# A change to a kernel

A Trainium2 kernel in raw Bass. Each change is traced through the code before it is run; then its result is given, and at the end why.

## The inputs

The reference program's inputs, by name, type and shape:

~~~text
x: float32 [625, 512]
src: int32 [20625]
dst: int32 [20625]
edge_type_2: int32 [20625]
L0_gnn_basis1: float32 [30, 512, 512]
L0_gnn_att1: float32 [2, 30]
L0_gnn_gate_w1: float32 [2, 512, 1]
L0_gnn_root1: float32 [512, 512]
L0_gnn_bias1: float32 [512]
L0_gnn_basis2: float32 [30, 512, 512]
L0_gnn_att2: float32 [2, 30]
L0_gnn_gate_w2: float32 [2, 512, 1]
L0_gnn_root2: float32 [512, 512]
L0_gnn_bias2: float32 [512]
L0_mix_W_qkv: float32 [512, 1536]
L0_mix_W_out: float32 [512, 512]
L0_mix_b_out: float32 [512]
L0_ffn_Wr: float32 [512, 8]
L0_ffn_br: float32 [8]
L0_ffn_W1: float32 [8, 512, 512]
L0_ffn_b1: float32 [8, 512]
L0_ffn_W2: float32 [8, 512, 512]
L0_ffn_b2: float32 [8, 512]
L1_gnn_W1: float32 [512, 128]
L1_gnn_b1: float32 [128]
L1_gnn_a1s: float32 [128]
L1_gnn_a1d: float32 [128]
L1_gnn_Wsk1: float32 [512, 128]
L1_gnn_bsk1: float32 [128]
L1_gnn_g1: float32 [128]
L1_gnn_be1: float32 [128]
L1_gnn_Wh1: float32 [16, 128, 512]
L1_gnn_bh1: float32 [16, 512]
L1_gnn_Wh2: float32 [16, 512, 128]
L1_gnn_bh2: float32 [16, 128]
L1_gnn_Wsk2: float32 [128, 1024]
L1_gnn_bsk2: float32 [1024]
L1_gnn_W2: float32 [128, 1024]
L1_gnn_b2: float32 [1024]
L1_gnn_a2s: float32 [1024]
L1_gnn_a2d: float32 [1024]
L1_gnn_g2: float32 [1024]
L1_gnn_be2: float32 [1024]
L1_gnn_Wsk3: float32 [1024, 512]
L1_gnn_bsk3: float32 [512]
L1_gnn_W3: float32 [1024, 512]
L1_gnn_b3: float32 [512]
L1_gnn_a3s: float32 [512]
L1_gnn_a3d: float32 [512]
L1_gnn_g3: float32 [512]
L1_gnn_be3: float32 [512]
L1_mix_Wq: float32 [512, 512]
L1_mix_Wkv: float32 [1024, 512]
L1_ffn_Wg: float32 [512, 8]
L1_ffn_W1: float32 [8, 512, 128]
L1_ffn_b1: float32 [8, 128]
L1_ffn_W2: float32 [8, 128, 512]
L1_ffn_b2: float32 [8, 512]
~~~

## The kernel

This version passes the check below. Parts that the changes do not touch are left out, as marked.

~~~python
from contextlib import ExitStack
import concourse.bass as bass
from concourse import mybir
ALU = mybir.AluOpType
ACT = mybir.ActivationFunctionType
AX_X = mybir.AxisListType.X
F32 = mybir.dt.float32
FR = mybir.dt.float32r
F16 = mybir.dt.float16
I32 = mybir.dt.int32
U32 = mybir.dt.uint32
P = 125
NT = 5
N = 625
ET = 165
SEGS = [(t, min(t + n, 165)) for k in range(0, 165, 22) for t, n in ((k, 8), (k + 8, 8), (k + 16, 6)) if t < 165]
KEY = 5760.0
MAGIC = 12582912.0
BIG = -1e30
PIECES = []
for _b in range(NT):
    _a = _b * N
# ... lines 23 to 26 left out
WIDE = ((0, 512), (512, N))
class Queue:
    def __init__(self, sem):
        self.sem, self.n, self.ops, self.seen, self.open = sem, 0, [], {}, []
    def __call__(self, fn, *after, inc=True):
        waits = []
        for s, v in after:
            if self.seen.get(id(s), 0) < v:
                self.seen[id(s)] = v
                waits.append((s, v))
        self.ops.append((waits, fn, inc))
        if inc:
            self.n += 1
        return (self.sem, self.n)
    def begin(self, reg, least):
        self.open.append((reg, least, self.n, self.ops, dict(self.seen)))
        self.ops = []
    def end(self):
        reg, least, n0, outer, seen = self.open.pop()
        body, self.ops, self.seen = self.ops, outer, seen
        self.ops.append((reg, least, n0, self.n - n0, body))
# ... lines 48 to 63 left out
def build(nc, A, out):
    ctx = ExitStack()
    with ctx:
        def sb(name, shape, dt=F32):
            return ctx.enter_context(nc.sbuf_tensor(name, shape, dt))
        def sem(name):
            return ctx.enter_context(nc.semaphore(name))
        PS = ctx.enter_context(nc.psum_tensor("PS", [128, 4096], F32))
        X = sb("X", [128, NT, 512])
# ... lines 73 to 110 left out
        AR = nc.alloc_sbuf_tensor_at("AR", [128, 48320], F32, offset=arena)
        def fr(name, off, *dims, p=128):
            return nc.alloc_sbuf_tensor_at(name, [p, *dims], FR, offset=arena + 4 * off)
        def f32(v):
            return v.bitcast(F32)
        def ar(off, *dims, p=128):
            n = 1
            for d in dims:
                n *= d
            v = AR[0:p, off:off + n]
            if len(dims) == 1:
                return v
            names = "abcdefgh"[:len(dims)]
            return v.rearrange("p (%s) -> p %s" % (" ".join(names), " ".join(names)),
                               **{k: d for k, d in zip(names, dims)})
        oXN, oXT, oG, oZ, oW1, oW2, oR2, oRING, oA, oOT, oR1, oWO, oB = (
            0, 2560, 5120, 10240, 15440, 19536, 23632, 25680, 31824, 33872, 36400, 38448, 40496)
        oD = (42048, 45184)
        Dp = [ar(o, NT, N + 1) for o in oD]
        D0, D1 = (d[:, :, 0:N] for d in Dp)
        s_pe, s_v, s_s, s_g = sem("s_pe"), sem("s_v"), sem("s_s"), sem("s_g")
        T, V, S, G = Queue(s_pe), Queue(s_v), Queue(s_s), Queue(s_g)
        Y = Queue(None)
        ve, se, ge, te, ye = nc.vector, nc.scalar, nc.gpsimd, nc.tensor, nc.sync
        all_loads = []
        def load(name, dst, src, *after):
            s = sem("d_" + name)
            def go(d=dst, r=src, s=s):
                ye.dma_start(d, r).then_inc(s, 16)
            Y(go, *after, inc=False)
            all_loads.append((s, 16))
            return (s, 16)
        slot_free = [[], [], [], []]
        slot_at = [0]
        held = set()
        def take():
            while slot_at[0] in held:
                slot_at[0] = (slot_at[0] + 1) % 4
            i = slot_at[0]
            slot_at[0] = (i + 1) % 4
            return i
        def sl(i, a, b, p=128):
            return PS[0:p, i * 1024 + a:i * 1024 + b]
        def mm(o, l, r, start, stop, *after, inc=False):
            return T(lambda: te.matmul(o, l, r, start=start, stop=stop), *after, inc=inc)
        def chain(o, pairs, *after):
            n = len(pairs)
            for i, pr in enumerate(pairs):
                t = mm(o, pr[0], pr[1], i == 0, i == n - 1, *(after if i == 0 else ()), *pr[2:], inc=(i == n - 1))
            return t
        def wide(i, pairs, *after):
            for a, b in WIDE:
                t = chain(sl(i, a, b), [(pr[0], pr[1][:, a:b], *pr[2:]) for pr in pairs], *after)
            return t
        def ts(o, i, s1, s2, op0, op1=None, *after, q=None):
            q = q or V
            e = ge if q is G else ve
            if op1 is None:
                return q(lambda: e.tensor_scalar(o, i, s1, None, op0), *after)
            return q(lambda: e.tensor_scalar(o, i, s1, s2, op0, op1), *after)
        def tt(o, a, b, op, *after, q=None):
            q = q or V
            e = ge if q is G else ve
            return q(lambda: e.tensor_tensor(o, a, b, op), *after)
        def stt(o, a, s, b, op0, op1, *after):
            return V(lambda: ve.scalar_tensor_tensor(out=o, in0=a, scalar=s, in1=b, op0=op0, op1=op1), *after)
        def ttr(o, a, b, init, op0, op1, acc, *after):
            return V(lambda: ve.tensor_tensor_reduce(out=o, in0=a, in1=b, scale=1.0, scalar=init, op0=op0, op1=op1,
                                                     accum_out=acc), *after)
        def vcopy(o, i, *after):
            return V(lambda: ve.tensor_copy(o, i), *after)
        def act(o, i, f, *after, bias=0.0, scale=1.0):
            if f == ACT.Copy:
                return S(lambda: se.activation(o, i, f, scale=scale), *after)
            return S(lambda: se.activation(o, i, f, bias=bias, scale=scale), *after)
        def evac(k, o, i, *after):
            return vcopy(o, i, *after) if k % 2 else act(o, i, ACT.Copy, *after)
        def col(v, c):
            return v[:, c * P:(c + 1) * P]
# ... lines 190 to 209 left out
        def load_basis():
            l, g = groups[loaded[0]]
            r = loaded[0] % 4
            loaded[0] += 1
            def go(l=l, g=g, r=r):
                ye.dma_start(ring[:, r, :, :], basis[l][:, g // 4, g % 4, :, :]).then_inc(s_ring[r], 16)
            Y(go, *([ring_done[r]] if ring_done[r] else []), inc=False)
            ring_n[r] += 16
            ring_tok[(l, g)] = (s_ring[r], ring_n[r])
# ... lines 219 to 245 left out
        def ln_stats(src, F, c, *after):
            n = max(1, F // 512)
            w = min(F, 512)
            for j in range(n):
                t = V(lambda c=c, j=j: ve.bn_stats(st[0:P, c, 6 * j:6 * j + 6], src[0:P, c, j * w:(j + 1) * w]),
                      *(after if j == 0 else ()))
            t = V(lambda c=c: ve.bn_aggr(mv[0:P, c, :], st[0:P, c, 0:6 * n]), t)
            return act(sd[0:P, c:c + 1], mv[0:P, c, 1:2], ACT.Sqrt, t, t_eps, bias=eps[0:P, :])
        def ln_scale(src, dst, c, t):
            t = V(lambda c=c: ve.reciprocal(rs[0:P, c:c + 1], sd[0:P, c:c + 1]), t)
            return ts(dst[0:P, c, :], src[0:P, c, :], mv[0:P, c, 0:1], rs[0:P, c:c + 1], ALU.subtract, ALU.mult, t)
        def ln_rows(src, dst, F, per):
            outs = []
            t = None
            for c in range(NT):
                n = ln_stats(src, F, c, *per[c])
                if c:
                    outs.append(ln_scale(src, dst, c - 1, t))
                t = n
            return outs + [ln_scale(src, dst, NT - 1, t)]
        def ln_affine_lrelu(y, F, g, be, c, *after):
            t = ln_stats(y, F, c, *after)
            t = V(lambda c=c: ve.reciprocal(rs[0:P, c:c + 1], sd[0:P, c:c + 1]), t)
            v = y[0:P, c, :]
            t = stt(v, v, mv[0:P, c, 0:1], g[0][0:P, :], ALU.subtract, ALU.mult, t, g[1])
            t = stt(v, v, rs[0:P, c:c + 1], be[0][0:P, :], ALU.mult, ALU.add, t, be[1])
            return stt(v, v, 0.2, v, ALU.mult, ALU.max, t)
        def transposes(src, c, nk, dstT, *after, k0=0, e=None):
            i = take()
            for k in range(nk):
                t = T(lambda k=k: te.transpose(sl(i, k * P, (k + 1) * P), src[0:P, c, (k0 + k) * 128:(k0 + k + 1) * 128],
                                               ident[0:P, 0:P]), *(list(after) + slot_free[i] + [t_id] if k == 0 else []),
                      inc=(k == nk - 1))
            t = evac(c if e is None else e, dstT[:, k0:k0 + nk, c * P:(c + 1) * P],
                     sl(i, 0, nk * P).rearrange("p (k n) -> p k n", k=nk), t)
            slot_free[i] = [t]
            return t
        XN = ar(oXN, NT, 512)
        XT = ar(oXT, 4, N)
        def gates(lay, c, t_in):
            i = take()
            t = chain(sl(i, 0, 2, P), [(XT[:, k, c * P:(c + 1) * P], gw[:, lay, k, :]) for k in range(4)],
                      t_in, t_gw, *slot_free[i])
            t = act(gate[0:P, c, :], sl(i, 0, 2, P), ACT.Sigmoid, t)
            slot_free[i] = [t]
            return t
        t_xn = ln_rows(X, XN, 512, [[t_x]] * NT)
        t_xt = [transposes(XN, c, 4, XT, t_xn[c]) for c in range(NT)]
        t_gate = [gates(0, c, t_xt[c]) for c in range(NT)]
        base = sc[0:120, 0:2, 0:4]
        def build_A(lay):
            for r in range(2):
                t = ts(Am[:, lay, 28 + 32 * r:32 + 32 * r], dmask[0:120, r, :], att[0:120, lay, r:r + 1], None, ALU.mult,
                       None, t_att, t_dm, t_am0)
            return t
        t_A = [build_A(0), build_A(1)]
        W = [ar(oW1, 2, 4, 512), ar(oW2, 2, 4, 512)]
        w_tok = [[], []]
        def combos(n, o, *after):
            l, g, q, e = n // 128, n // 4 % 32, n % 2, n // 2 % 2
            u = 2 * (g % 4) + e
            r = n // 4 % 4
            t = mm(o[64 * q:64 * q + 64, :], Am[:, l, 28 - 4 * u:92 - 4 * u], ring[:, r, q, e * 512:e * 512 + 512],
                   u == 0, u == 7, ring_tok[(l, g)], t_A[l], *(after if u == 0 else ()), inc=(n % 4 == 3))
            if n % 4 == 3:
                ring_done[r] = t
                if loaded[0] < 64:
                    load_basis()
            return t
        def combo_out(l, tg, o, t, *after):
            r_ = []
            for q in range(2):
                for r in range(2):
                    p = 64 * (tg % 2) + 32 * q
                    i = 64 * q + 32 * r
                    r_.append(act(W[l][p:p + 32, r, tg // 2, :], o[i:i + 32, :], ACT.Copy, t, *after))
            w_tok[l] += r_
            return r_
# ... lines 324 to 329 left out
        NS = len(SEGS)
# ... lines 331 to 334 left out
        tw = tt(ind, ge_[:, 0:NT, :], ge_[:, 1:NT + 1, :], ALU.subtract, tw)
        cs0, cs1 = take(), take()
        for i, b0, b1 in ((cs0, 0, 3), (cs1, 3, 5)):
            tw2 = T(lambda i=i, b0=b0, b1=b1: te.matmul(
# ... lines 339 to 347 left out
        slot_free[cs0] = slot_free[cs1] = [t_fl]
# ... lines 349 to 351 left out
        CB = PS[:, 3584:4096]
# ... lines 353 to 358 left out
        def units(n):
            for _ in range(n):
                u = unit[0]
                if u == 256:
                    return
                l, tg, q = u // 128, u % 128 // 16, u % 16
                tk = combos(u, CB, *unit[1])
                if q == 15:
                    unit[1] = combo_out(l, tg, CB, tk)
                unit[0] += 1
        def one_hots(g):
            u, v = SEGS[g]
            r = []
            for t in range(u, v):
                o = oh[g % 2 * 8 + t - u]
                ts(ar(o, 320, p=P).bitcast(F16)[:, 0:N], iota[0:P, :], ef[:, 0, t:t + 1], ef[:, 2, t:t + 1],
                   ALU.is_equal, ALU.mult, t_io, *t_e, *seg_done[g % 2])
                x = ts(ar(o + 320, 320, p=P).bitcast(F16)[:, 0:N], iota[0:P, :], ef[:, 1, t:t + 1], None, ALU.is_equal)
            return x
# ... lines 378 to 394 left out
                def block_mm(b=b, g=g, u=u, v=v):
                    with te.If_ne(regs[b], 0):
                        for t in range(u, v):
                            o = oh[g % 2 * 8 + t - u]
                            for blk, p0, p1 in PIECES:
                                if blk == b:
                                    te.matmul(PS[0:P, p0:p1], ar(o + 320, 320, p=P).bitcast(F16)[:, b * P:(b + 1) * P],
                                              ar(o, 320, p=P).bitcast(F16)[:, p0 - b * N:p1 - b * N],
                                              start=False, stop=False, skip_group_check=True)
# ... lines 404 to 439 left out
        def root1(c, o, *after):
            mm(o, ones[0:1, 0:P], bias1, True, False, t_b1, t_ones, *t_r1, t_xt[c], *after)
            for k, a, b, w in R1:
                mm(o[:, a:b], XT[:, k, c * P:(c + 1) * P], w, False, False)
        R2 = ar(oR2, 4, 512)
        t_r2 = load("r2", R2, A["L0_gnn_root2"].rearrange("(k p) n -> p k n", p=128), *ring_done)
        def root2(c, o, *after):
            mm(o, ones[0:2, 0:P], bias2, True, False, t_b2, t_b3, t_r2, t_xt[c], *after)
            for k in range(4):
                mm(o, XT[:, k, c * P:(c + 1) * P], R2[:, k, :], False, False)
        held.update((0, 1))
        bank = [PS[0:P, 512 * c:512 * c + 512] for c in range(4)]
        for c in (0, 1):
            root1(c, bank[c], t_flush[0], t_flush[1])
        i = take()
        tw = T(lambda i=i: te.matmul(sl(i, 0, 10, 1), ones[0:P, 0:1], sm[0:P, 3, 0:2, 0:5], start=True, stop=True),
               t_many, t_ones, *slot_free[i])
# ... lines 457 to 459 left out
        t_adj_end = list(t_flush) + list(d0_tok) + list(d1_tok) + list(t_cbs)
        Wqkv = ar(oRING, 4, 1536)
        t_wqkv = load("wqkv", Wqkv, A["L0_mix_W_qkv"].rearrange("(k p) n -> p k n", p=128), *ring_done)
        def phi(o, i, tmpb, t, *after):
            a = ts(tmpb, i, 0.0, None, ALU.min, None, t, *after)
            b = act(tmpb, tmpb, ACT.Exp, a)
            return stt(o, i, 0.0, tmpb, ALU.max, ALU.add, b)
        def mix(got, Wq, Wk, Wv, vscale, oq, ot, okv, okr, t_w, t_in, *after):
            qT = ar(oq, 4, N)
            tb = [ar(ot + 625 * i, 625) for i in range(2)]
            KV = ar(okv, 4, 128)
            KS = ar(okv + 512, 4, 128)
# ... lines 472 to 476 left out
            for m in range(4):
                i = take()
                t = wide(i, [(Wq[:, k, m * 128:(m + 1) * 128], XT[:, k, :]) for k in range(4)], t_w, *t_in, *slot_free[i])
                t = phi(qT[:, m, :], sl(i, 0, N), tb[m % 2], t, *after, *tfree[m % 2])
                tfree[m % 2] = [t]
# ... lines 482 to 484 left out
            for c in range(NT):
                i = take()
                for j, Wx in enumerate((Wk, Wv)):
                    t = chain(sl(i, 512 * j, 512 * j + 512, P), [(XT[:, k, c * P:(c + 1) * P], Wx(k)) for k in range(4)],
                              *slot_free[i])
                b = act(vr[0:P, c, :, 0:128], sl(i, 512, 1024, P).rearrange("p (m e) -> p m e", m=4), ACT.Copy, t, *after,
                        scale=vscale)
                a = phi(kr[0:P, c, :], sl(i, 0, 512, P), tb[c % 2][0:P, 0:512], t, *after, *tfree[c % 2])
# ... lines 493 to 498 left out
            for m in range(4):
                if m % 2 == 0:
                    i = take()
                o = sl(i, m % 2 * 512, m % 2 * 512 + 129)
                t = chain(o, [(kr[0:P, c, m * 128:(m + 1) * 128], vr[0:P, c, m, 0:129]) for c in range(NT)],
                          t1, *tkv, *slot_free[i])
                a = vcopy(KV[0:64, m, 0:64], o[0:64, 0:64], t, tz)
# ... lines 506 to 512 left out
        GXh = fr("GXh", oG, 2, NT, 8, 16, 4, p=P)
        GXl = [fr("GXl%d" % i, o, 2, NT, 8, 16, 4, p=P) for i, o in enumerate((oOT, oRING))]
        ZT = ar(oZ, 2, 4, N)
        Dr = [fr("Dr%d" % i, oD[i], NT, N + 1) for i in range(2)]
        exact = {q: ctx.enter_context(e.register("exact_%d" % k)) for k, (q, e) in enumerate(((T, te), (S, se)))}
        def gx_rows(lay, r, src, c, t_g, after_h, after_l):
            i = src[0:P, c, :].rearrange("p (j v t) -> p j v t", j=4, v=8)
            h, l = (x[0:P, r, c, :, :, :].rearrange("p v t j -> p j v t") for x in (GXh, GXl[lay]))
            a = S(lambda: se.activation(h, i, ACT.Copy, scale=gate[0:P, c, r:r + 1]), t_g, *after_h)
            return [a, stt(l, i, gate[0:P, c, r:r + 1], f32(h), ALU.mult, ALU.subtract, a, t_g, *after_l)]
        def z_unit(i, lay, r, kc, *after):
# ... lines 524 to 540 left out
        def z_mul(lay, t_gx, *after):
            tz = []
            for r in range(2):
                for kc in range(4):
                    i = take()
                    t = z_unit(i, lay, r, kc, *t_gx[r], *t_D[r], *slot_free[i])
                    t = evac(kc, ZT[:, r, kc, :], sl(i, 198, 198 + N), t, *after)
                    slot_free[i] = [t]
                    tz.append(t)
            return tz
        t_gx, t_D = [], []
        for r in range(2):
# ... lines 553 to 565 left out
            for b in range(NT):
                t_D[r].append(act(Dr[r][0:P, b, :], Dp[r][0:P, b, :], ACT.Copy, (d0_tok, d1_tok)[r][b], t_pad))
            S.end()
        t_z = z_mul(0, t_gx, *t_adj_end)
# ... lines 570 to 572 left out
        def layer1(c):
            if c < 4:
                i, o = c // 2, bank[c]
            else:
                i = take()
                o = sl(i, 0, 512, P)
                root1(c, o, *slot_free[i])
# ... lines 580 to 589 left out
        def turn1(c):
            t_xt[c] = transposes(XN, c, 4, XT, t_relu[c])
        def gate1(c):
            t_gate[c] = gates(1, c, t_xt[c])
            for r in range(2):
                t_gx2[r] += gx_rows(1, r, XN, c, t_gate[c], [*t_z, *tkv], [*t_z, *tkv, *tq])
        got = []
        for n, _ in enumerate(mix(got, Wqkv[:, :, 0:512], lambda k: Wqkv[:, k, 512:1024], lambda k: Wqkv[:, k, 1024:1536], 1.0,
                     oOT, oOT + 2500, oRING + 5120, 5060, t_wqkv, t_xt, *t_z, *t_adj_end)):
            if n == 8:
                layer1(0)
        qT, KV, KS, tq, tkv, tb, tfree = got
        OT = ar(oOT + 3750, 4, N)
        t_ot = []
        def mix_out(m):
            i, j = take(), take()
            wide(i, [(KV[:, m, :], qT[:, m, :])], *tkv, *tq, *slot_free[i])
            t = wide(j, [(KS[:, m, :], qT[:, m, :])], *slot_free[j])
            a = ts(tb[m % 2], sl(j, 0, N), 1e-6, None, ALU.add, None, t, *tfree[0], *tfree[1])
            b = V(lambda z=tb[m % 2]: ve.reciprocal(z, z), a)
            t = tt(OT[:, m, :], sl(i, 0, N), tb[m % 2], ALU.mult, b)
            tfree[m % 2] = [t]
            slot_free[i] = slot_free[j] = [t]
            t_ot.append(t)
# ... lines 614 to 630 left out
        WO = ar(oW1 + 2048, 4, 512)
        t_wo = load("wo", WO, A["L0_mix_W_out"].rearrange("(k p) n -> p k n", p=128), *t_lay1)
        t_z2 = z_mul(1, t_gx2, *t_lay1)
        C, MN = D0, D1
# ... lines 635 to 640 left out
        def logits(i, c, wx, br, *after):
            pairs = [(XT[:, k, c * P:(c + 1) * P], wx[:, k, :]) for k in range(4)]
            if br is not None:
                pairs.append((ones[0:1, 0:P], br))
            return chain(sl(i, 512 + 8 * c, 520 + 8 * c, P), pairs, *after, t_xt[c])
        lg = take()
        lg_free = list(slot_free[lg])
        def turn2(c):
            t_xt[c] = transposes(XN, c, 4, XT, t_xn[c], t_l2[c])
        t_l2, t_xn = [], []
        for c in range(NT):
            if c < 4:
                i, o = c // 2, bank[c]
            else:
                i = take()
                o = sl(i, 0, 512, P)
                root2(c, o, *slot_free[i])
# ... lines 658 to 661 left out
            for k in range(4):
                t = mm(o, OT[:, k, cs], WO[:, k, :], False, k == 3, t_wo, *t_ot, inc=k == 3)
            t_l2.append(t)
            t = tt(X[0:P, c, :], X[0:P, c, :], o, ALU.add, t, *t_xn)
            if c in (1, 3, 4):
                slot_free[i] = [t]
                held.discard(i)
            t = ln_stats(X, 512, c, t)
            t_xn.append(ln_scale(X, XN, c, t))
# ... lines 671 to 680 left out
        t_lg8 = t
        exp_off = [oW1, oRING, oG, oW2]
        exp_free = [t_l2, t_z2, t_z2, t_l2]
        exp_tok = {}
        def load_expert(e):
            s = e % 4
            w1 = ar(exp_off[s], 4, 512)
            w2 = ar(exp_off[s] + 2048, 4, 512)
            a = load("e1_%d" % e, w1, A["L0_ffn_W1"][e].rearrange("(k p) n -> p k n", p=128), *exp_free[s])
            b = load("e2_%d" % e, w2, A["L0_ffn_W2"][e].rearrange("(k p) n -> p k n", p=128), *exp_free[s])
            exp_tok[e] = (w1, w2, a, b)
# ... lines 692 to 695 left out
        XH, XL = fr("XH", oZ, NT, 512, p=P), fr("XL", oZ + 2560, NT, 512, p=P)
        t_spl = []
        for c in range(NT):
            a = act(XH[:, c, :], XN[0:P, c, :], ACT.Copy, t_xn[c], *t_l2)
            t_spl.append(tt(XL[:, c, :], XN[0:P, c, :], f32(XH[:, c, :]), ALU.subtract, a, q=G))
        def softmax8(i, t):
            L = sl(i, 512, 552, P).rearrange("p (c e) -> p c e", e=8)
# ... lines 703 to 713 left out
        t = softmax8(lg, t_lg8)
        t_lg = [t]
        for c in range(NT):
            ti = V(lambda c=c: ve.max_index(smi[0:P, c, :], sm[0:P, 3, c, :], sm[0:P, 2, c, :]), t)
        t = vcopy(sc[0:P, 3, :], smi[0:P, :, 0], ti)
        for c in range(NT):
            t_m = ts(sm[0:P, 5, c, :], iota8[0:P, :], sc[0:P, 3, c:c + 1], None, ALU.is_equal, None, t, t_i8)
        M = sm[0:P, 5, :, :]
        EM = sm[0:P, 4, :, :]
        t_em = [ts(EM[:, 0, :], M[:, 0, :], 0.0, None, ALU.mult, None, t_m)]
        for c in range(1, NT):
            t_em.append(tt(EM[:, c, :], EM[:, c - 1, :], M[:, c - 1, :], ALU.add, t_em[-1], t_m))
        i = 3
        t = chain(sl(i, 0, 40, P), [(tri[0:P, :], M.rearrange("p c e -> p (c e)"), t_m),
                                    (ones[0:P, 0:P], EM.rearrange("p c e -> p (c e)"), t_em[-1])], t_tri, t_ones, *slot_free[i])
        t2 = chain(sl(i, 512, 520, 1), [(ones[0:P, 0:1], EM[:, NT - 1, :]), (ones[0:P, 0:1], M[:, NT - 1, :])])
        MT = ar(oB, N, p=8)
        for c in range(NT):
            tm_ = T(lambda c=c: te.transpose(PS[0:8, 2560 + c * P:2560 + c * P + P] if c < 4 else PS[0:8, 2048:2048 + P],
                                             M[:, c, :], ident[0:P, 0:P]), t_m, *slot_free[2], inc=(c == NT - 1))
        t_cnt = vcopy(icnt[:, :], sl(i, 512, 520, 1), t2)
        t = tt(sm[0:P, 0, :, :], sl(i, 0, 40, P).rearrange("p (c e) -> p c e", e=8), M, ALU.mult, t)
        slot_free[i] = [t]
        t = V(lambda: ve.tensor_reduce(sc[0:P, 4, :], sm[0:P, 0, :, :], AX_X, ALU.add), t)
        t_key = stt(key[0:P, :], sc[0:P, 3, :], 1024.0, sc[0:P, 4, :], ALU.mult, ALU.add, t)
        t_MT = [act(MT[:, 0:500], PS[0:8, 2560:3060], ACT.Copy, tm_, *t_l2),
                act(MT[:, 500:N], PS[0:8, 2048:2048 + P], ACT.Copy, tm_, *t_l2)]
        t_acc = list(t_xn)
        dgk = ar(oRING + 4096 + 1280, NT, P, p=P)
        for c in range(NT):
            td = ts(dgk[:, c, :], ident[0:P, 0:P], key[0:P, c:c + 1], None, ALU.mult, None, t_key, *t_l2)
        i = 3
        for c in range(NT):
            for a, b in ([(c * P, (c + 1) * P)] if c < 4 else [(500, 512), (512, 625)]):
                t_dk = mm(sl(i, a, b), ones[0:P, :], dgk[:, c, a - c * P:b - c * P], True, True, td, *slot_free[i],
                          inc=(b == N))
        krow = ar(oG + 4096, N)
        t_kr = vcopy(krow, sl(i, 0, N), t_dk, *t_l2)
        slot_free[i] = [t_kr]
        Sx = [fr("Sx%d" % q, oRING + 4096 + 640 * q, NT, 128, p=P) for q in range(3)]
        PTx = [fr("PTx%d" % q, oR2 + 640 * q, N) for q in range(3)]
        xs = [ar(oXN + 512 * q, 4, 128) for q in range(3)]
        h1 = [ar(oXN + 1536 + 512 * q, 4, 128) for q in range(2)]
        ysh = [fr("ysh%d" % q, oXT + 1024 * q, 512) for q in range(2)]
        ysl = [fr("ysl%d" % q, oXT + 1024 * q + 512, 512) for q in range(2)]
        BG, BH, BY = PS[:, 2560:3072], PS[:, 3072:3584], PS[:, 3584:4096]
        t_all = [x for f in slot_free for x in f] + t_MT
        S_free, PT_free, xs_free, h1_free, ys_free = [[t_dk]] * 3, [[]] * 3, [[]] * 3, [[]] * 2, [[]] * 2
        g_free, h_free, y_free = list(t_all), list(t_all), list(t_all)
        after0 = [t_kr, t_pc, *t_l2, *t_spl, *t_lg]
        def sel(q, e, j):
            for c in range(NT):
                a = ts(Sx[q][:, c, :], iota[0:P, 0:128], float(1024 * e + j), key[0:P, c:c + 1], ALU.add, ALU.is_equal,
                       *after0, *S_free[q])
            return a
        def selT(q, e, j):
            return ts(PTx[q][:, :], krow, float(1024 * e + j), pcol[:, 0:1], ALU.subtract, ALU.is_equal, *after0,
                      *PT_free[q])
        def gather(q, tS):
            for k in range(4):
                for c in range(NT):
                    for w, x in enumerate((XH, XL)):
                        t = T(lambda k=k, c=c, x=x: te.matmul(
                            BG[:, k * 128:(k + 1) * 128], x[:, c, k * 128:(k + 1) * 128], Sx[q][:, c, :],
                            start=(c == 0 and x is XH), stop=(c == NT - 1 and x is XL)),
                            tS, *t_spl, *g_free, inc=(k == 3 and c == NT - 1 and w == 1))
            S_free[q] = [t]
            a = act(xs[q][:, :, :].rearrange("p k s -> p (k s)"), BG, ACT.Copy, t, *xs_free[q])
            g_free[:] = [a]
            return a
        def up(e, q, hq, t_in):
            w1 = exp_tok[e][0]
            for f in range(4):
                t = chain(BH[:, f * 128:(f + 1) * 128], [(w1[:, k, f * 128:(f + 1) * 128], xs[q][:, k, :]) for k in range(4)],
                          t_in, exp_tok[e][2], *h_free)
            xs_free[q] = [t]
            return t
        def relu(e, hq, t):
            for f in range(4):
                a = ts(h1[hq][:, f, :], BH[:, f * 128:(f + 1) * 128], fb1[:, e, f:f + 1], 0.0, ALU.add, ALU.max, t, t_fb1,
                       *h1_free[hq])
            h_free[:] = [a]
            return a
        def down(e, hq, yq, t_in):
            w2 = exp_tok[e][1]
            t = chain(BY, [(h1[hq][:, f, :], w2[:, f, :]) for f in range(4)], t_in, exp_tok[e][3], *y_free)
            h1_free[hq] = [t]
            a = act(ysh[yq][:, :], BY, ACT.Copy, t, *ys_free[yq], *after0)
            b = tt(ysl[yq][:, :], BY, f32(ysh[yq][:, :]), ALU.subtract, a)
            y_free[:] = [b]
            return t, b
        def back(pq, yq, t_in):
            for c in range(NT):
                for w, y in enumerate((ysh, ysl)):
                    t = T(lambda c=c, y=y, w=w: te.matmul(
                        PS[0:P, 512 * c:512 * c + 512], PTx[pq][:, c * P:(c + 1) * P], y[yq][:, :],
                        start=False, stop=False, skip_group_check=True), *t_in,
                        inc=(c == NT - 1 and w == 1))
            PT_free[pq] = [t]
            ys_free[yq] = [t]
            return t
        nreg = {q: ctx.enter_context(e.register("rows_%d" % k)) for k, (q, e) in enumerate(((T, te), (V, ve), (S, se)))}
        for c in range(NT):
            T(lambda c=c: te.matmul(PS[0:P, 512 * c:512 * c + 512], MT[:, c * P:(c + 1) * P], fb2, start=True,
                                    stop=False, skip_group_check=True), *t_MT, t_fb2, *slot_free[0], *slot_free[1], inc=False)
        t_xs = gather(0, sel(0, 0, 0))
        t_back = None
        for e in range(8):
            q = e % 2
            if e < 7:
                tS = sel((e + 1) % 2, e + 1, 0)
            tP = selT(q, e, 0)
            th = up(e, q, 0, t_xs)
            if e < 7:
                t_xs = gather((e + 1) % 2, tS)
            tr = relu(e, 0, th)
            tw, ty = down(e, 0, q, tr)
            if e:
                tb_ = back((e - 1) % 2, (e - 1) % 2, t_back)
            t_back = (tP, ty)
            for qq, en in ((T, te), (V, ve), (S, se)):
                qq(lambda en=en, r=nreg[qq], e=e: en.reg_load(r, icnt[0:1, e:e + 1]), t_cnt, inc=False)
            for j in range(128, N, 128):
                for qq in (T, V, S):
                    qq.begin(nreg[qq], j + 1)
                tS2 = sel(2, e, j)
                tP2 = selT(2, e, j)
                a = gather(2, tS2)
                a = up(e, 2, 1, a)
                a = relu(e, 1, a)
                tw, ty2 = down(e, 1, (q + 1) % 2, a)
                tb_ = back(2, (q + 1) % 2, (tP2, ty2))
            for j in range(128, N, 128):
                for qq in (T, V, S):
                    qq.end()
            exp_free[e % 4] = [tw]
            if e + 4 < 8:
                load_expert(e + 4)
        tb_ = back(1, 1, t_back)
        t_ffn = tb_
        t_xn, t_xt = [], []
        for i in range(4):
            slot_free[i] = [*g_free, *h_free, *y_free, tb_]
        slot_at[0] = 3
        def turn3(c):
            t_xt.append(transposes(XN, c, 4, XT, t_xn[c], t_ffn, e=0))
        for c in range(NT):
            t_acc[c] = stt(X[0:P, c, :], PS[0:P, 512 * c:512 * c + 512], sm[0:P, 3, c, 0:1], X[0:P, c, :], ALU.mult, ALU.add,
                           tb_, t_acc[c])
            slot_free[c // 2] = [t_acc[c]] + slot_free[c // 2]
            n = ln_stats(X, 512, c, t_acc[c])
            if c:
                t_xn.append(ln_scale(X, XN, c - 1, t_st))
                turn3(c - 1)
            t_st = n
        t_xn.append(ln_scale(X, XN, NT - 1, t_st))
        turn3(NT - 1)
        oWH, oW1C, oSG, oXA, oBV, oPT, oHM, oTM, oE = 31824, 40016, 40016, 41284, 15440, 22112, oRING, 25304, 28432
        WC = ar(oW1C, 2, 4, 128)
        Wq1 = ar(oWH + 2048, 4, 512)
        Wkv1 = ar(oWH + 4096, 4, 1024)
        s_wh = [sem("wh%d" % i) for i in range(4)]
        wh_free = [list(t_l2) + [t_cb2]] * 4
        wh = []
        def load_heads(g):
            s = g % 4
            a = ar(oWH + 2048 * s, 2, 512)
            b = ar(oWH + 2048 * s + 1024, 2, 4, 128)
            def go1(g=g, a=a, s=s):
                ye.dma_start(a, A["L1_gnn_Wh1"][2 * g:2 * g + 2].rearrange("h p n -> p h n")).then_inc(s_wh[s], 16)
            Y(go1, *wh_free[s], inc=False)
            for j in range(2):
                def go2(g=g, b=b, s=s, j=j):
                    ye.dma_start(b[:, j, :, :], A["L1_gnn_Wh2"][2 * g + j].rearrange("(k p) n -> p k n", p=128)).then_inc(s_wh[s], 16)
                Y(go2, inc=False)
            wh.append((a, b, (s_wh[s], 48 * (g // 4 + 1))))
        t_mq = load("mq", Wq1, A["WqT"].rearrange("(k p) n -> p k n", p=128), *t_l2, t_cb2)
        t_mkv = load("mkv", Wkv1, A["WkvT"].rearrange("(k p) n -> p k n", p=128), *t_l2, t_cb2)
        load_heads(0)
        t_wc1 = load("wc1", WC[:, 0, :, :], A["L1_gnn_W1"].rearrange("(k p) n -> p k n", p=128), *t_l2, t_MT[1], t_ffn)
        t_wc2 = load("wc2", WC[:, 1, :, :], A["L1_gnn_Wsk1"].rearrange("(k p) n -> p k n", p=128), *t_l2, t_MT[1], t_ffn)
        bv, t_bv = {}, {}
        o_ = oBV
        for nm, F in (("a1s", 128), ("a1d", 128), ("g1", 128), ("be1", 128), ("a2s", 1024), ("a2d", 1024), ("g2", 1024),
                      ("be2", 1024), ("a3s", 512), ("a3d", 512), ("g3", 512), ("be3", 512)):
            bv[nm] = ar(o_, F)
            t_bv[nm] = load(nm, bv[nm], A["L1_gnn_" + nm].rearrange("(a n) -> a n", a=1).to_broadcast([128, F]), t_ffn)
            o_ += F
        bb1 = ar(41912, 128, p=2)
        t_bb1 = [load("bb1a", bb1[0:1, :], A["L1_gnn_b1"].rearrange("(a n) -> a n", a=1), t_ffn),
                 load("bb1b", bb1[1:2, :], A["L1_gnn_bsk1"].rearrange("(a n) -> a n", a=1), t_ffn)]
        h1r = ar(oXN, NT, 128)
        t_h = []
        def rows1(c):
            i = take()
            t = chain(sl(i, 0, 128, P), [(XT[:, k, c * P:(c + 1) * P], WC[:, 0, k, :]) for k in range(4)], t_wc1, t_xt[c],
                      *slot_free[i])
            t = act(h1r[0:P, c, :], sl(i, 0, 128, P), ACT.Copy, t, *t_xt[0:2])
            slot_free[i] = [t]
            t_h.append(t)
        for c in range(NT):
            rows1(c)
        PT = ar(oPT, NT, N)
        tM = ar(oTM, NT, N)
        E = ar(oE, NT, N)
        wab = [None, ar(oPT, 4, 128), ar(31640, 1, 128), ar(oSG, 8, 128)]
        def score_weights(l, Wk, K, scr, t_w, *after):
            t = None
            for k in range(K):
                for j, a in enumerate(("a%ds" % l, "a%dd" % l)):
                    t = ttr(scr, Wk(k), bv[a], 0.0, ALU.mult, ALU.add, wa[:, j, k:k + 1], *t_w, t_bv[a], *after,
                            *([t] if t else []))
            for k in range(K):
                t2 = ts(wab[l][:, k, :], ones[:, :], wa[:, 0, k:k + 1], None, ALU.mult, None, t, t_ones, *after)
            return t2
        def scores(l, xT, K, t_wa, *after):
            i, j = take(), take()
            t = wide(i, [(wab[l][:, k, :], xT[:, k, :]) for k in range(K)], t_wa, *after, *slot_free[i])
            for c in range(NT):
                t2 = chain(sl(j, c, c + 1, P), [(xT[:, k, c * P:(c + 1) * P], wa[:, 1, k:k + 1]) for k in range(K)],
                           *slot_free[j])
            for c in range(NT):
                m = ttr(tM[0:P, c, :], sl(i, 0, N, P), MN[0:P, c, :], -3e38, ALU.add, ALU.max, sc[0:P, 2, c:c + 1], t,
                        t_c[c], *after)
            slot_free[i] = [m]
            d = vcopy(sc[0:P, 1, :], sl(j, 0, NT, P), t2)
            slot_free[j] = [d]
            m = tt(sc[0:P, 3, :], sc[0:P, 2, :], sc[0:P, 1, :], ALU.add, m, d)
            m = stt(sc[0:P, 4, :], sc[0:P, 3, :], 0.2, sc[0:P, 3, :], ALU.mult, ALU.max, m)
            m = tt(sc[0:P, 5, :], sc[0:P, 1, :], sc[0:P, 4, :], ALU.subtract, m)
            m = stt(sc[0:P, 6, :], sc[0:P, 1, :], 0.2, sc[0:P, 4, :], ALU.mult, ALU.subtract, m)
            return m, t
        def numerators(c, t):
            a = act(E[0:P, c, :], tM[0:P, c, :], ACT.Exp, t, bias=sc[0:P, 5, c:c + 1])
            b = act(tM[0:P, c, :], tM[0:P, c, :], ACT.Exp, bias=sc[0:P, 6, c:c + 1], scale=0.2)
            x = tt(E[0:P, c, :], E[0:P, c, :], tM[0:P, c, :], ALU.max, a, b)
            x = ttr(E[0:P, c, :], E[0:P, c, :], C[0:P, c, :], 0.0, ALU.mult, ALU.add, sc[0:P, 7, c:c + 1], x)
            x = V(lambda c=c: ve.reciprocal(sc[0:P, 8, c:c + 1], sc[0:P, 7, c:c + 1]), x)
            return ts(tM[0:P, c, 0:P], ident[0:P, 0:P], sc[0:P, 8, c:c + 1], None, ALU.mult, None, x)
        def coefs(c, x, t_s):
            i = take()
            for s in range(NT):
                y = mm(sl(i, s * 128, s * 128 + P, P), E[0:P, c, s * P:(s + 1) * P], tM[0:P, c, 0:P], True, True, x,
                       *slot_free[i], inc=(s == NT - 1))
            y = evac(c, PT[0:P, :, c * P:(c + 1) * P],
                     sl(i, 0, 640, P).rearrange("p (s d) -> p s d", s=NT)[:, :, 0:P], y, t_s)
            slot_free[i] = [y]
            return y
        x1r = ar(oXN + 640, NT, 128)
        x1T = ar(oXN + 1280, 1, N)
        acc = ar(oXN + 1920, 625)
        got = []
        steps = mix(got, Wq1, lambda k: Wkv1[:, k, 0:512], lambda k: Wkv1[:, k, 512:1024], 1.0 / N,
                    oG, oG + 2500, oG + 3750, oZ, t_mq, t_xt + [t_mkv], t_ffn)
        t_wa = score_weights(1, lambda k: WC[:, 0, k, :], 4, E[:, 0, 0:128], [t_wc1], t_ffn)
        t_nm = []
        t_sc, t_s = scores(1, XT, 4, t_wa, t_ffn, *t_xt)
        for c in range(NT):
            t_nm.append(numerators(c, t_sc))
            if c < 4:
                next(steps)
        t_pt = []
        for c in range(NT):
            t_pt.append(coefs(c, t_nm[c], t_s))
            next(steps)
        t_mw = slot_free[(slot_at[0] + 3) % 4]
        for q in range(1, 4):
            wh_free[q] = list(t_mw)
            load_heads(q)
        tl = []
        for c in range(NT):
            i = take()
            cs = slice(c * P, (c + 1) * P)
            t = chain(sl(i, 0, 128, P), [(PT[0:P, s, cs], h1r[0:P, s, :]) for s in range(NT)]
                      + [(XT[:, k, cs], WC[:, 1, k, :]) for k in range(4)] + [(ones[0:2, 0:P], bb1)],
                      *t_pt, *t_h, t_wc2, *t_bb1, *slot_free[i])
            t_agg1 = t
            t = act(x1r[0:P, c, :], sl(i, 0, 128, P), ACT.Copy, t)
            slot_free[i] = [t]
            tl.append(ln_affine_lrelu(x1r, 128, (bv["g1"], t_bv["g1"]), (bv["be1"], t_bv["be1"]), c, t))
        for _ in steps:
            pass
        qT, KV, KS, tq, tkv, tb, tfree = got
        t_x1T = [transposes(x1r, c, 1, x1T, tl[c]) for c in range(NT)]
        W2C = ar(oXT, 2048)
        t_w2c = [load("w2c", W2C[:, 0:1024], A["L1_gnn_W2"], t_agg1),
                 load("w2d", W2C[:, 1024:2048], A["L1_gnn_Wsk2"], t_agg1)]
        bb2 = ar(oXN, 1024, p=2)
        t_bb2 = [load("bb2a", bb2[0:1, :], A["L1_gnn_b2"].rearrange("(a n) -> a n", a=1), *t_x1T, t_agg1),
                 load("bb2b", bb2[1:2, :], A["L1_gnn_bsk2"].rearrange("(a n) -> a n", a=1), *t_x1T, t_agg1)]
        NP = N + 1
        x1h, x1l = fr("x1h", oPT, NP), fr("x1l", oPT + 632, NP)
        HMh = [fr("HMh%d" % i, (oTM, oG)[i], 4, NP) for i in range(2)]
        HMl = [fr("HMl%d" % i, (oTM, oG)[i] + 4 * NP, 4, NP) for i in range(2)]
        tmp = [ar(o, NP) for o in (oPT + 1264, oPT + 1904, oTM + 8 * NP, oTM + 8 * NP + 640)]
        wsp = [[fr("wh%s%d" % (x, q), oZ + 1024 + 1024 * (2 * q + i), 1024) for i, x in enumerate("hl")] for q in range(2)]
        sg = [ar(oSG + 640 * i, 625) for i in range(2)]
        hm_free = [[*t_pt, t_agg1], None]
        sg_free = [[t_agg1], [t_agg1]]
        ws_free = [[tkv, tkv] for _ in range(2)]
        tmp_free = [[*t_pt, t_agg1] for _ in range(4)]
        t_pad = [act(v, zer[:, 0:1], ACT.Copy, t_zer, t_agg1) for v in (x1h[:, N:NP], x1l[:, N:NP])]
        t = act(x1h[:, 0:N], x1T[:, 0, :], ACT.Copy, *t_x1T, t_agg1)
        t_x1s = tt(x1l[:, 0:N], x1T[:, 0, :], f32(x1h[:, 0:N]), ALU.subtract, t, *t_x1T)
        def split_weights(h, k):
            w = wh[h // 2]
            q = h % 2
            hi, lo = wsp[q]
            v = w[1][:, q, :, :].rearrange("p k n -> p (k n)") if k else w[0][:, q, :]
            ks = slice(512 * k, 512 * k + 512)
            a = act(hi[:, ks], v, ACT.Copy, w[2], *ws_free[q][k])
            b = tt(lo[:, ks], v, f32(hi[:, ks]), ALU.subtract, a, w[2], *ws_free[q][k], q=G)
            if q and k:
# ... lines 1027 to 1030 left out
        def thrice(i, trios, *after):
            for a, b in ((0, 314), (314, NP)):
                t = chain(sl(i, 198 + a, 198 + b), [(l, r[:, a:b]) for lh, ll, rh, rl in trios for l, r in ((lh, rh), (lh, rl), (ll, rh))],
                          *after)
            return t
        def head_first(h, tw):
# ... lines 1037 to 1041 left out
            def relu_(f):
                i = take()
                fs = slice(f * 128, (f + 1) * 128)
                t = thrice(i, [(hi[:, fs], lo[:, fs], x1h, x1l)], tw, t_x1s, *t_pad, *slot_free[i])
                if f >= 2:
                    t = ts(tmp[f], sl(i, 198, 824), bh1[:, h, f:f + 1], 0.0, ALU.add, ALU.max, t, t_bh1, *tmp_free[f])
                else:
                    t = act(tmp[f], sl(i, 198, 824), ACT.Relu, t, t_bh1, *tmp_free[f], bias=bh1[:, h, f:f + 1])
                slot_free[i] = [t]
                tr[f] = t
            def hi_(f):
                hs[f] = act(HMh[q][:, f, :], tmp[f], ACT.Copy, tr[f], *hm_free[q])
            def lo_(f):
                b = tt(HMl[q][:, f, :], tmp[f], f32(HMh[q][:, f, :]), ALU.subtract, hs[f], tr[f], *hm_free[q])
                tmp_free[f] = [b]
                th.extend([hs[f], b])
# ... lines 1058 to 1062 left out
        def head_second(h, th):
            q = h % 2
            hi, lo = wsp[q]
            i = take()
            ks = [slice(512 + k * 128, 640 + k * 128) for k in range(4)]
            t = thrice(i, [(hi[:, ks[k]], lo[:, ks[k]], HMh[q][:, k, :], HMl[q][:, k, :]) for k in range(4)], *th, *slot_free[i])
# ... lines 1069 to 1078 left out
        for c in range(NT):
            i = take()
            cs = slice(c * P, (c + 1) * P)
            for m in range(4):
# ... lines 1083 to 1097 left out
        for h in range(17):
# ... lines 1099 to 1109 left out
            tw[1] = ts2
        x1a = ar(oXA, N)
        t_xa = stt(x1a, acc, 1.0 / 16.0, x1T[:, 0, :], ALU.mult, ALU.mult, t_ac)
        t_head = [*hm_free[0], *hm_free[1], t_ac]
        W3C = ar(oWH, 2, 8, 512)
        t_w3 = [load("w3c", W3C[:, 0, :, :], A["L1_gnn_W3"].rearrange("(k p) n -> p k n", p=128), *t_head),
                load("w3d", W3C[:, 1, :, :], A["L1_gnn_Wsk3"].rearrange("(k p) n -> p k n", p=128), *t_head)]
# ... lines 1117 to 1119 left out
        t_sc, t_s = scores(2, x1a.unsqueeze(1), 1, t_wa, t_xa, *t_head)
        t_h, t_nm = [], []
        for c in range(NT):
            i = take()
            for j in range(2):
                t = chain(sl(i, 512 * j, 512 * j + 512, P), [(x1a[:, c * P:(c + 1) * P], W2C[:, 512 * j:512 * j + 512])],
                          t_xa, *t_w2c, *slot_free[i])
            t_nm.append(numerators(c, t_sc))
            t = act(h2r[0:P, c, :], sl(i, 0, 1024, P), ACT.Copy, t, *t_xm)
            slot_free[i] = [t]
            t_h.append(t)
        t_pt = [coefs(c, t_nm[c], t_s) for c in range(NT)]
        t_wa = score_weights(3, lambda k: W3C[:, 0, k, :], 8, E[:, 0, 0:512], t_w3, *t_pt, *sg_free[0], *sg_free[1])
        tl = []
        for c in range(NT):
            i = take()
            cs = slice(c * P, (c + 1) * P)
            for j in range(2):
                js = slice(512 * j, 512 * j + 512)
                t = chain(sl(i, 512 * j, 512 * j + 512, P), [(PT[0:P, s, cs], h2r[0:P, s, js]) for s in range(NT)]
                          + [(x1a[:, cs], W2C[:, 1024 + 512 * j:1536 + 512 * j]), (ones[0:2, 0:P], bb2[:, js])],
                          *t_pt, *t_h, *t_bb2, *slot_free[i])
            t_agg2 = t
            t = act(x2r[0:P, c, :], sl(i, 0, 1024, P), ACT.Copy, t, *t_xm)
            slot_free[i] = [t]
            tl.append(ln_affine_lrelu(x2r, 1024, (bv["g2"], t_bv["g2"]), (bv["be2"], t_bv["be2"]), c, t))
# ... lines 1146 to 1152 left out
        t_sc, t_s = scores(3, x2T, 8, t_wa, *t_x2T, t_agg2)
        t_h, t_nm = [], []
        for c in range(NT):
            i = take()
            t = chain(sl(i, 0, 512, P), [(x2T[:, k, c * P:(c + 1) * P], W3C[:, 0, k, :]) for k in range(8)], *t_w3, *t_x2T,
                      *slot_free[i])
            t_h3 = t
            t_nm.append(numerators(c, t_sc))
            t = act(h3r[0:P, c, :], sl(i, 0, 512, P), ACT.Copy, t, *t_x2T)
            slot_free[i] = [t]
            t_h.append(t)
        t_pt = [coefs(c, t_nm[c], t_s) for c in range(NT)]
        t_bb3 = [load("bb3a", bb3[0:1, :], A["L1_gnn_b3"].rearrange("(a n) -> a n", a=1), t_agg2),
                 load("bb3b", bb3[1:2, :], A["L1_gnn_bsk3"].rearrange("(a n) -> a n", a=1), t_agg2)]
        EW1 = ar(oRING, 4, 8, 128)
        EW2 = ar(oWH, 8, 512)
        t_ew = [load("ew1_%d" % k, EW1[:, k, :, :], A["L1_ffn_W1"][:, k * 128:(k + 1) * 128, :].rearrange("e p f -> p e f"),
                     *t_pt) for k in range(4)]
# ... lines 1171 to 1173 left out
        XT = ar(oBV, 4, N)
        t_x3, t_xn, t_xt = [], [], []
        lg = take()
        lg_free = list(slot_free[lg])
        for c in range(NT):
            i = take()
            if i == lg:
                i = take()
            cs = slice(c * P, (c + 1) * P)
            t = chain(sl(i, 0, 512, P), [(PT[0:P, s, cs], h3r[0:P, s, :]) for s in range(NT)]
                      + [(x2T[:, k, cs], W3C[:, 1, k, :]) for k in range(8)] + [(ones[0:2, 0:P], bb3)],
                      *t_pt, *t_h, *t_bb3, *slot_free[i])
            t_agg3 = t
            t = act(x3r[0:P, c, :], sl(i, 0, 512, P), ACT.Copy, t, *t_x2T)
            slot_free[i] = [t]
            if c:
                t_xt.append(transposes(XN, c - 1, 4, XT, t_xn[c - 1], t_wa))
            if c > 1:
                t_lg2 = logits(lg, c - 2, wg, None, t_wg, *lg_free)
# ... lines 1193 to 1196 left out
        logits(lg, 3, wg, None, t_wg)
        t_xt.append(transposes(XN, 4, 4, XT, t_xn[4], t_wa))
        t = softmax8(lg, logits(lg, 4, wg, None, t_wg))
        up0 = []
        for e in range(2):
            i = take()
            up0.append((i, wide(i, [(EW1[:, k, e, :], XT[:, k, :]) for k in range(4)], *t_ew, *t_xt, *slot_free[i])))
        top = sm[0:P, 3, :, 0:2]
        t = tt(sc[0:P, 0, :], sm[0:P, 3, :, 0], sm[0:P, 3, :, 1], ALU.add, t)
# ... lines 1206 to 1208 left out
        TP = [ar(oG + 1250 + 625 * i, 625) for i in range(2)]
        tt_ = []
        for j in range(2):
            for c in range(NT):
                td = ts(dg[:, j, c, :], ident[0:P, 0:P], sm[0:P, 4, c, j:j + 1], None, ALU.mult, None, t, t_agg3)
            i = take()
            for c in range(NT):
                for a, b in ([(c * P, (c + 1) * P)] if c < 4 else [(500, 512), (512, 625)]):
# ... lines 1217 to 1221 left out
        GB = [ar(oG + 2500 + 625 * i, 625) for i in range(4)]
        HS = ar(oZ, 8, N)
        gfree = [[], []]
        t_hs = []
        for e in range(8):
# ... lines 1227 to 1229 left out
            else:
                i = take()
                t = wide(i, [(EW1[:, k, e, :], XT[:, k, :]) for k in range(4)], *t_ew, *t_xt, *slot_free[i])
            gs = []
            for j in range(2):
# ... lines 1235 to 1241 left out
        for c in range(NT):
            i = take()
            t = chain(sl(i, 0, 512, P), [(HS[:, e, c * P:(c + 1) * P], EW2[:, e, :], t_hs[e]) for e in range(8)]
                      + [(twos[:, 0:P], eb2)], t_ew2, t_eb2, t_twos, *slot_free[i])
            t = tt(X[0:P, c, :], X[0:P, c, :], sl(i, 0, 512, P), ALU.add, t, *t_xn)
            slot_free[i] = [t]
            def go(c=c):
                ye.dma_start(out[c * P:(c + 1) * P, :], X[0:P, c, :]).then_inc(s_out, 16)
# ... lines 1250 to 1252 left out
        def _(eng):
            Y.run(eng)
            eng.wait_ge(s_out, 16 * NT)
        @block.tensor
        def _(eng):
            T.run(eng)
        @block.vector
        def _(eng):
            V.run(eng)
        @block.scalar
        def _(eng):
            S.run(eng)
        @block.gpsimd
        def _(eng):
            G.run(eng)
_PLAIN = ["x", "L0_gnn_basis1", "L0_gnn_root1", "L0_gnn_bias1", "L0_gnn_basis2", "L0_gnn_root2", "L0_gnn_bias2",
          "L0_mix_W_qkv", "L0_mix_W_out", "L0_mix_b_out", "L0_ffn_Wr", "L0_ffn_br", "L0_ffn_W1", "L0_ffn_W2", "L0_ffn_b2",
          "L1_gnn_W1", "L1_gnn_b1", "L1_gnn_a1s", "L1_gnn_a1d", "L1_gnn_Wsk1", "L1_gnn_bsk1", "L1_gnn_g1", "L1_gnn_be1",
          "L1_gnn_Wh1", "L1_gnn_Wh2", "L1_gnn_Wsk2", "L1_gnn_bsk2", "L1_gnn_W2", "L1_gnn_b2", "L1_gnn_a2s", "L1_gnn_a2d",
          "L1_gnn_g2", "L1_gnn_be2", "L1_gnn_Wsk3", "L1_gnn_bsk3", "L1_gnn_W3", "L1_gnn_b3", "L1_gnn_a3s", "L1_gnn_a3d",
          "L1_gnn_g3", "L1_gnn_be3", "L1_ffn_Wg", "L1_ffn_W1", "L1_ffn_W2", "L1_ffn_b2"]
def kernel(**inputs):
# ... lines 1275 to 1291 left out
    a["c_iota"] = np.tile(np.arange(625, dtype=np.float16), (128, 1))
    a["c_iota8"] = np.tile(np.arange(8, dtype=np.float32), (128, 1))
# ... lines 1294 to 1296 left out
    a["c_dmask"] = np.repeat(np.tile(np.eye(4, dtype=np.float32), (30, 1))[:, None, :], 2, axis=1)
    nc = bacc.Bacc("TRN2", target_bir_lowering=False, num_devices=1)
    arrays, args = {}, {}
    for name, v in a.items():
        v = np.ascontiguousarray(v)
        arrays[f"in_{name}"] = v
        args[name] = nc.dram_tensor(f"in_{name}", v.shape, mb.dt.from_np(v.dtype), kind="ExternalInput").ap()
    o = nc.dram_tensor("out_0", (625, 512), mb.dt.float32, kind="ExternalOutput").ap()
# ... lines 1305 to 1308 left out
~~~

## The check

Each version is built for the chip and then run in the instruction-level simulator with its race detector on. The run must end, and the outputs must be finite and agree with the reference within bounds. A version can fail by a data race, a semaphore race, a deadlock, NaN or inf, wrong values, a read of memory that it has not written, or a refusal by the build. The simulator fills memory that was never written with NaN and refuses most reads of bytes that still belong to an earlier tile.

## Change 1, to the kernel above

~~~diff
--- before.py
+++ after.py
@@ -816,7 +816,7 @@
         for c in range(NT):
             T(lambda c=c: te.matmul(PS[0:P, 512 * c:512 * c + 512], MT[:, c * P:(c + 1) * P], fb2, start=True,
                                     stop=False, skip_group_check=True), *t_MT, t_fb2, *slot_free[0], *slot_free[1], inc=False)
-        t_xs = gather(0, sel(0, 0, 0))
+        t_xs = t_b2s = gather(0, sel(0, 0, 0))
         t_back = None
         for e in range(8):
             q = e % 2
@@ -851,6 +851,19 @@
                 load_expert(e + 4)
         tb_ = back(1, 1, t_back)
         t_ffn = tb_
+        oWH, oW1C, oSG, oXA, oBV, oPT, oHM, oTM, oE = 31824, 40016, 40016, 41284, 15440, 22112, oRING, 25304, 28432
+        WC = ar(oW1C, 2, 4, 128)
+        t_wc1 = load("wc1", WC[:, 0, :, :], A["L1_gnn_W1"].rearrange("(k p) n -> p k n", p=128), *t_l2, t_MT[1], t_b2s)
+        t_wc2 = load("wc2", WC[:, 1, :, :], A["L1_gnn_Wsk1"].rearrange("(k p) n -> p k n", p=128), *t_l2, t_MT[1], t_b2s)
+        h1r = ar(oXN, NT, 128)
+        t_h = []
+        def rows1(c):
+            i = take()
+            t = chain(sl(i, 0, 128, P), [(XT[:, k, c * P:(c + 1) * P], WC[:, 0, k, :]) for k in range(4)], t_wc1, t_xt[c],
+                      *slot_free[i])
+            t = act(h1r[0:P, c, :], sl(i, 0, 128, P), ACT.Copy, t, *t_xt[0:2])
+            slot_free[i] = [t]
+            t_h.append(t)
         t_xn, t_xt = [], []
         for i in range(4):
             slot_free[i] = [*g_free, *h_free, *y_free, tb_]
@@ -865,11 +878,13 @@
             if c:
                 t_xn.append(ln_scale(X, XN, c - 1, t_st))
                 turn3(c - 1)
+                if c > 1:
+                    rows1(c - 2)
             t_st = n
         t_xn.append(ln_scale(X, XN, NT - 1, t_st))
         turn3(NT - 1)
-        oWH, oW1C, oSG, oXA, oBV, oPT, oHM, oTM, oE = 31824, 40016, 40016, 41284, 15440, 22112, oRING, 25304, 28432
-        WC = ar(oW1C, 2, 4, 128)
+        rows1(NT - 2)
+        rows1(NT - 1)
         Wq1 = ar(oWH + 2048, 4, 512)
         Wkv1 = ar(oWH + 4096, 4, 1024)
         s_wh = [sem("wh%d" % i) for i in range(4)]
@@ -890,8 +905,6 @@
         t_mq = load("mq", Wq1, A["WqT"].rearrange("(k p) n -> p k n", p=128), *t_l2, t_cb2)
         t_mkv = load("mkv", Wkv1, A["WkvT"].rearrange("(k p) n -> p k n", p=128), *t_l2, t_cb2)
         load_heads(0)
-        t_wc1 = load("wc1", WC[:, 0, :, :], A["L1_gnn_W1"].rearrange("(k p) n -> p k n", p=128), *t_l2, t_MT[1], t_ffn)
-        t_wc2 = load("wc2", WC[:, 1, :, :], A["L1_gnn_Wsk1"].rearrange("(k p) n -> p k n", p=128), *t_l2, t_MT[1], t_ffn)
         bv, t_bv = {}, {}
         o_ = oBV
         for nm, F in (("a1s", 128), ("a1d", 128), ("g1", 128), ("be1", 128), ("a2s", 1024), ("a2d", 1024), ("g2", 1024),
@@ -902,17 +915,6 @@
         bb1 = ar(41912, 128, p=2)
         t_bb1 = [load("bb1a", bb1[0:1, :], A["L1_gnn_b1"].rearrange("(a n) -> a n", a=1), t_ffn),
                  load("bb1b", bb1[1:2, :], A["L1_gnn_bsk1"].rearrange("(a n) -> a n", a=1), t_ffn)]
-        h1r = ar(oXN, NT, 128)
-        t_h = []
-        def rows1(c):
-            i = take()
-            t = chain(sl(i, 0, 128, P), [(XT[:, k, c * P:(c + 1) * P], WC[:, 0, k, :]) for k in range(4)], t_wc1, t_xt[c],
-                      *slot_free[i])
-            t = act(h1r[0:P, c, :], sl(i, 0, 128, P), ACT.Copy, t, *t_xt[0:2])
-            slot_free[i] = [t]
-            t_h.append(t)
-        for c in range(NT):
-            rows1(c)
         PT = ar(oPT, NT, N)
         tM = ar(oTM, NT, N)
         E = ar(oE, NT, N)
~~~

### Trace

1. Hunks in order.
   - Hunk 1: the token of the first `gather` also gets the name `t_b2s`.
   - Hunk 2: offsets, `WC`, both `wc` loads, `h1r`, `t_h` and `rows1` now stand before the final `slot_free` reset. The loads wait `t_b2s` where they waited `t_ffn`.
   - Hunk 3: `rows1(c - 2)` is called inside the LayerNorm loop for c = 2, 3, 4, and `rows1(3)`, `rows1(4)` after `turn3(NT - 1)`. Each takes a PSUM slot.
   - Hunks 4 and 5: the old loads and the old `rows1` with its loop go away.

2. Is the earlier load into `WC` safe against `MT`? `WC` covers arena floats 40016 to 41040, and `MT` starts at oB = 40496 with 625 floats, so they overlap. The readers of `MT` are the five bias matmuls on T, issued with `inc=False` just before `gather(0, ...)`. `t_b2s` is the S copy of BG, which waits for the last gather matmul. The Trainium skill's TensorE page says that matmuls start and complete in program order, so the bias matmuls have finished by then. The lower part, 40016 to 40496, belongs to `WO`, and `*t_l2` covers its readers. No expert buffer reaches this range: `oW2` ends at 23632, and `oRING + 4096` ends at 31824, with `dgk` below that. This one closes.

3. Names: `rows1` reads `XT`, `t_xt`, `t_wc1` and `h1r`. `t_xt` is rebound before the first call, and the closure sees the new list. At c = 2, `turn3(0)` and `turn3(1)` have run, so `t_xt[0:2]` has two entries.

4. Does `h1r` overwrite `XN` that is still needed? `h1r` row c sits at oXN + 128c. Rows 0 to 3 lie in `XN` chunk 0 (512 floats) and row 4 in the start of chunk 1. The copy waits `*t_xt[0:2]`, the evacuations behind the transposes of those chunks. Chunks 2 to 4 begin at oXN + 1024. Closed by that wait.

5. Who owns which slot? Slot i is PS columns 1024i to 1024i + 1024. The expert accumulators are at 512c: c = 0, 1 in slot 0, c = 2, 3 in slot 1, c = 4 at 2048:2560, the first bank of slot 2. After the reset each slot's list is `[*g_free, *h_free, *y_free, tb_]`, and `slot_at[0] = 3`. The read of accumulator c is added only by `slot_free[c // 2] = [t_acc[c]] + ...` when the loop reaches c.

6. The old order, run by hand:
   - c = 1: turn3(0) takes slot 3.
   - c = 2: turn3(1) takes 0, whose list has acc0 and acc1.
   - c = 3: turn3(2) takes 1, whose list has acc2 and acc3.
   - c = 4: turn3(3) takes 2, whose list has acc4.
   - turn3(4) then takes 3.
   
   Each slot was taken only once its accumulators were listed.

7. The new order:
   - c = 1: turn3(0) takes 3.
   - c = 2: turn3(1) takes 0, then rows1(0) takes 1.
   - c = 3: turn3(2) takes 2.
   - c = 4: turn3(3) takes 3, rows1(1) takes 0 and rows1(2) never gets a turn before it; it is issued as `rows1(c - 2)` with c = 4.
   
   The last entry mixes up calls.

8. Correction to step 7: c = 3 runs turn3(2) on slot 2, then rows1(1) on slot 3. c = 4 runs turn3(3) on slot 0, then rows1(2) on slot 1. After the loop come turn3(4) on 2, rows1(3) on 3 and rows1(4) on 0.

9. Is rows1(0) on slot 1 safe at c = 2, with acc3 unread? It writes `sl(1, 0, 128)`, columns 1024:1152, in bank 2. Accumulator 3 is at 1536:2048, bank 3. acc2 is in the list. The `start` flag clears only bank 2's bits. Harmless.

10. Is turn3(2) on slot 2 safe at c = 3? The four transposes write `sl(2, 0, 500)`, columns 2048:2548, bank 4, partitions 0 to 124. Accumulator 4 is in exactly that bank and is read by `t_acc[4] = stt(X[0:P, 4, :], PS[0:P, 2048:2560], ...)` in the next trip. The transposes wait `t_xn[2]`, `t_ffn`, `t_id` and `slot_free[2]`, which holds only the old tokens and `tb_`. None of them is `t_acc[4]`. In the other direction, acc4 waits `tb_` and the older `t_acc[4]`, not these transposes. On V, acc4 follows ln_scale(2), the same instruction that releases T, so T writes bank 4 while V reads it.

11. Could a held slot shift this? `held.discard(i)` releases 0 and 1 in the printed lines, and no printed line holds 2. The lines left out around `lg` are not used.

12. The PSUM page states that a TensorE write and a VectorE read of one bank and quadrant need ordering. Here nothing orders them, and the bytes are also live. Wrong values for rows 500 to 624 could follow, but the unordered pair is met first. The forecast is a data race between turn3(2)'s transposes and the read of accumulator 4 in bank 4.

Verdict before the run: it fails with a data race (chance of passing: 3 in 100).

### Result

The version failed with a data race.

~~~text
PsumBankConflict: PSUM bank conflict (core 0): PE WRITE(PS) and the earlier DVE READ(PS) both use PSUM bank 4, partitions 0-31, and nothing orders them: the earlier instruction is DVE instruction #787 and engine PE is only synchronized with DVE instructions through #786.
Prior Instruction I-11365 : DVE TensorScalarPtr out=[dt.float32@X_set+2048:[[2560, 125], [1, 512]]] in=[dt.float32@PS_set+2048:[[4096, 125], [1, 512]], dt.float32@sm_set+152:[[240, 125], [1, 1]], dt.float32@X_set+2048:[[2560, 125], [1, 512]]] op0=AluOpType.mult reverse0=False op1=AluOpType.add reverse1=False apply_transpose=False is_tensor_scalar_addr=False is_scalar_tensor_tensor=True is_tensor_tensor_scan=False negate_second_output=False  update:S[s_v]++1
Current Instruction I-7749 :  PE Matmult wait:S[s_v]>=1106 out=[dt.float32@PS_set+2048:[[4096, 128], [1, 125]]] in=[dt.float32@ident_set:[[128, 125], [1, 125]], dt.float32@AR_49_set+1024:[[48320, 125], [1, 128]]] start_tensor_calc=True stop_tensor_calc=True is_transpose=True tile_size=(128, 128) tile_position=(0, 0) 
~~~

## Trying a fix

Step 10 found this fault: the PE write at PS+2048, reading AR+1024 (`XN` chunk 2), is turn3(2) in bank 4. DVE #787 is accumulator 4's read; PE is synchronized only through #786. Slot 2 must stay withheld until `t_acc[4]` is listed.

~~~diff
--- before.py
+++ after.py
@@ -869,4 +869,5 @@
             slot_free[i] = [*g_free, *h_free, *y_free, tb_]
         slot_at[0] = 3
+        held.add(2)
         def turn3(c):
             t_xt.append(transposes(XN, c, 4, XT, t_xn[c], t_ffn, e=0))
@@ -875,4 +876,6 @@
                            tb_, t_acc[c])
             slot_free[c // 2] = [t_acc[c]] + slot_free[c // 2]
+            if c == 4:
+                held.discard(2)
             n = ln_stats(X, 512, c, t_acc[c])
             if c:
@@ -886,4 +889,5 @@
         rows1(NT - 2)
         rows1(NT - 1)
+        slot_at[0] = 1
         Wq1 = ar(oWH + 2048, 4, 512)
         Wkv1 = ar(oWH + 4096, 4, 1024)
~~~

The ten takes become 3, 0, 1, 3, 0, 1, 2, 3, 0, 1, and the first use of slot 2 waits `t_acc[4]`. Slot 1 is reused by turn3(3) only with `t_acc[3]` listed; rows1(0) before it touches bank 2 alone. Resetting the cursor to 1 keeps later slot numbers as before. The remaining risk is the earlier `WC` load, whose range may meet a buffer named only in left-out lines. Chance of passing: 85 in 100.

The patched version passed the check.

The pass confirms order against accumulator 4 in the simulator; nothing ran on a chip. The patch cures the fault and keeps `rows1` interleaved. It gives up slot 2 until c = 4, so turn3(2) waits for slot 3's evacuation. "Slot 2 must stay withheld" is too strong: giving `rows1` a PSUM place outside the rotation would also keep slot 2 back until c = 4. `slot_at[0] = 1` makes the next take reuse rows1(4)'s slot, and no run tested it alone.

## Why change 1 failed

The rule comes from the Trainium skill's PSUM page: two engines on one bank and quadrant must be ordered. That page says the chip raises `PSUM_COLLISION` and readers get wrong data; the transposes could also overwrite live sums (not run). So the fault is one that a chip can meet wherever the two accesses overlap in time. Before the change only the transposes took slots in the loop, so slot 2 came up at c = 4, just after `slot_free[c // 2]` had gained the last accumulator's read.

The trace in hindsight. The forecast was right, decided by steps 8 and 10.

Step 2 is false in "40016 to 40496, belongs to `WO`": `WO = ar(oW1 + 2048, 4, 512)` covers 17488 to 19536. The printed user of the lower part is `OT = ar(oOT + 3750, 4, N)`, 37622 to 40122, whose reading matmuls `*t_l2` covers; no printed line names a user of 40122 to 40496. Also false there is "`oRING + 4096` ends at 31824": that expert buffer ends at 29776.

Step 7 is false in "turn3(3) takes 3, rows1(1) takes 0"; the slots are 0 for turn3(3) and 3 for rows1(1), as step 8 corrects.

Step 10 is false in "partitions 0 to 124": the output spans 128 partitions, 0 to 127.

The patched version's pass showed no fault in the earlier `WC` load.

To carry over. When a change adds a `take()` to a loop that rotates PSUM slots, rerun the rotation for every later caller and check that each slot's free list already holds the reads of data still live in the banks that the caller writes.
